# Inverse transform: channel halves split over the partition halves, one PSUM bank per image for the turned modes, and a re-laid column table

A Trainium2 kernel in raw Bass, reviewed for correctness before it was run.

## The reference

~~~python
import numpy as np
import jax
import jax.numpy as jnp
def _softmax(x, axis=-1):
    return jax.nn.softmax(x, axis=axis)
def _gelu(x):
    return jax.nn.gelu(x, approximate=True)
def _silu(x):
    return jax.nn.silu(x)
def _sigmoid(x):
    return jax.nn.sigmoid(x)
def _layernorm(x, axis=-1, eps=1e-05):
    m = jnp.mean(x, axis=axis, keepdims=True)
    v = jnp.var(x, axis=axis, keepdims=True)
    return (x - m) / jnp.sqrt(v + eps)
def _scatter_add(tgt, idx, src, axis=0):
    return tgt.at[idx].add(src)
def _segment_sum(src, seg, n):
    return jax.ops.segment_sum(src, seg, n)
kernel_name = 'mk_conv_seq_d2_conv_nchw64_r2_2a6a9c'
def setup_inputs(seed: int=0):
    np.random.seed(seed)
    _w = jnp.asarray
    def _rec_inputs():
        import jax
        import jax.numpy as jnp
        _gk = jax.random.key(seed)
        x = -0.000125 + 0.9999 * jax.random.normal(jax.random.fold_in(_gk, 1), (8, 32, 128, 128), jnp.float32)
        return x
    x = _rec_inputs()
    def _L0_conv_setup():
        import jax, jax.numpy as jnp
        import numpy as np
        K = 3
        D = 1
        G = 8
        BN_EPS = 1e-05
        key = jax.random.key(seed)
        ks = jax.random.split(key, 8)
        N, C, H, W = (8, 32, 128, 128)
        k2 = K * K
        x = jax.random.normal(ks[0], (N, C, H, W), jnp.float32)
        conv_w = jax.random.normal(ks[1], (G * k2, C), jnp.float32) * (2.0 / C) ** 0.5
        bn_gamma = jnp.ones((G * k2,), jnp.float32)
        bn_beta = jnp.zeros((G * k2,), jnp.float32)
        bn_mean = jax.random.normal(ks[2], (G * k2,), jnp.float32) * 0.01
        bn_var = jax.random.uniform(ks[3], (G * k2,), jnp.float32, 0.5, 1.5)
        lamb_l = jax.random.normal(ks[4], (C,), jnp.float32) * 0.1
        lamb_h = jax.random.normal(ks[5], (C,), jnp.float32) * 0.1
        inside_all = jax.random.normal(ks[6], (C, 1, 1), jnp.float32) * 0.1
        return {'x': x, 'conv_w': conv_w, 'bn_gamma': bn_gamma, 'bn_beta': bn_beta, 'bn_mean': bn_mean, 'bn_var': bn_var, 'lamb_l': lamb_l, 'lamb_h': lamb_h, 'inside_all': inside_all}
    _L0_conv_all = _L0_conv_setup()
    _L0_conv_in = {k: v for k, v in _L0_conv_all.items() if k in ('conv_w', 'bn_gamma', 'bn_beta', 'bn_mean', 'bn_var', 'lamb_l', 'lamb_h', 'inside_all')}
    del _L0_conv_all
    def _L1_conv_setup():
        import jax, jax.numpy as jnp
        import numpy as np
        from jax import lax
        CUTOFF = 0.25
        SIGMA = 1.0
        RADIUS = 4
        def _gauss_kernel(sigma=SIGMA, radius=RADIUS):
            x = np.arange(-radius, radius + 1, dtype=np.float32)
            k = np.exp(-0.5 * (x / sigma) ** 2)
            return jnp.asarray(k / k.sum())
        def _blur_axis(x, axis, kernel):
            r = (kernel.shape[0] - 1) // 2
            pad = [(0, 0)] * x.ndim
            pad[axis] = (r, r)
            xp = jnp.pad(x, pad, mode='edge')
            out = jnp.zeros_like(x)
            for i in range(kernel.shape[0]):
                out = out + kernel[i] * lax.slice_in_dim(xp, i, i + x.shape[axis], axis=axis)
            return out
        def gaussian_smoothing_4d(x):
            k = _gauss_kernel().astype(x.dtype)
            for ax in range(4):
                x = _blur_axis(x, ax, k)
            return x
        def dht_2d(x):
            return (jnp.fft.fftn(x, axes=(2, 3)).real - jnp.fft.fftn(jnp.flip(x, axis=(2, 3)), axes=(2, 3)).imag).astype(x.dtype)
        def _neg_k(a):
            return jnp.roll(jnp.flip(a, axis=(-2, -1)), shift=(1, 1), axis=(-2, -1))
        def compl_mul2d(x1, x2):
            x1n, x2n = (_neg_k(x1), _neg_k(x2))
            e = lambda a, b: jnp.einsum('bixy,ioxy->boxy', a, b)
            return 0.5 * (e(x1, x2) - e(x1n, x2n) + e(x1, x2n) + e(x1n, x2))
        key = jax.random.key(seed)
        k1, k2 = jax.random.split(key)
        B, Cin, Cout, H, W, M1, M2 = (16, 32, 32, 64, 64, 20, 20)
        x = jax.random.normal(k1, (B, Cin, H, W), dtype=jnp.float32)
        scale = 1.0 / (Cin * Cout)
        w1 = scale * jax.random.uniform(k2, (Cin, Cout, M1, M2), dtype=jnp.float32)
        return {'x': x, 'w1': w1}
    _L1_conv_all = _L1_conv_setup()
    _L1_conv_in = {k: v for k, v in _L1_conv_all.items() if k in ('w1',)}
    del _L1_conv_all
    return {'x': x, 'L0_conv_conv_w': _L0_conv_in['conv_w'], 'L0_conv_bn_gamma': _L0_conv_in['bn_gamma'], 'L0_conv_bn_beta': _L0_conv_in['bn_beta'], 'L0_conv_bn_mean': _L0_conv_in['bn_mean'], 'L0_conv_bn_var': _L0_conv_in['bn_var'], 'L0_conv_lamb_l': _L0_conv_in['lamb_l'], 'L0_conv_lamb_h': _L0_conv_in['lamb_h'], 'L0_conv_inside_all': _L0_conv_in['inside_all'], 'L1_conv_w1': _L1_conv_in['w1']}
def reference(x, L0_conv_conv_w, L0_conv_bn_gamma, L0_conv_bn_beta, L0_conv_bn_mean, L0_conv_bn_var, L0_conv_lamb_l, L0_conv_lamb_h, L0_conv_inside_all, L1_conv_w1):
    import jax
    import jax.numpy as jnp
    def _L0_conv_ref(x, conv_w, bn_gamma, bn_beta, bn_mean, bn_var, lamb_l, lamb_h, inside_all):
        import jax, jax.numpy as jnp
        import numpy as np
        K = 3
        D = 1
        G = 8
        BN_EPS = 1e-05
        N, C, H, W = x.shape
        k2 = K * K
        pooled = x.mean(axis=(2, 3))
        lf = pooled @ conv_w.T
        lf = (lf - bn_mean) * (bn_gamma / jnp.sqrt(bn_var + BN_EPS)) + bn_beta
        lf = jnp.tanh(lf).reshape(N, G, 1, k2, 1)
        p = D * (K - 1) // 2
        xp = jnp.pad(x, ((0, 0), (0, 0), (p, p), (p, p)), mode='reflect')
        patches = jnp.stack([xp[:, :, i * D:i * D + H, j * D:j * D + W] for i in range(K) for j in range(K)], axis=2)
        xu = patches.reshape(N, G, C // G, k2, H * W)
        low_part = jnp.sum(xu * lf, axis=3).reshape(N, C, H, W)
        gap = x.mean(axis=(2, 3), keepdims=True)
        out_low = (low_part * (inside_all + 1.0) - inside_all * gap) * lamb_l[None, :, None, None]
        out_high = x * (lamb_h[None, :, None, None] + 1.0)
        return out_low + out_high
    def _L1_conv_ref(x, w1):
        import jax, jax.numpy as jnp
        import numpy as np
        from jax import lax
        CUTOFF = 0.25
        SIGMA = 1.0
        RADIUS = 4
        def _gauss_kernel(sigma=SIGMA, radius=RADIUS):
            x = np.arange(-radius, radius + 1, dtype=np.float32)
            k = np.exp(-0.5 * (x / sigma) ** 2)
            return jnp.asarray(k / k.sum())
        def _blur_axis(x, axis, kernel):
            r = (kernel.shape[0] - 1) // 2
            pad = [(0, 0)] * x.ndim
            pad[axis] = (r, r)
            xp = jnp.pad(x, pad, mode='edge')
            out = jnp.zeros_like(x)
            for i in range(kernel.shape[0]):
                out = out + kernel[i] * lax.slice_in_dim(xp, i, i + x.shape[axis], axis=axis)
            return out
        def gaussian_smoothing_4d(x):
            k = _gauss_kernel().astype(x.dtype)
            for ax in range(4):
                x = _blur_axis(x, ax, k)
            return x
        def dht_2d(x):
            return (jnp.fft.fftn(x, axes=(2, 3)).real - jnp.fft.fftn(jnp.flip(x, axis=(2, 3)), axes=(2, 3)).imag).astype(x.dtype)
        def _neg_k(a):
            return jnp.roll(jnp.flip(a, axis=(-2, -1)), shift=(1, 1), axis=(-2, -1))
        def compl_mul2d(x1, x2):
            x1n, x2n = (_neg_k(x1), _neg_k(x2))
            e = lambda a, b: jnp.einsum('bixy,ioxy->boxy', a, b)
            return 0.5 * (e(x1, x2) - e(x1n, x2n) + e(x1, x2n) + e(x1n, x2))
        B, _, H, W = x.shape
        Cout, M1, M2 = (w1.shape[1], w1.shape[2], w1.shape[3])
        x_ht = dht_2d(x)
        out_ht = jnp.zeros((B, Cout, H, W), dtype=x.dtype)
        out_ht = out_ht.at[:, :, :M1, :M2].set(compl_mul2d(x_ht[:, :, :M1, :M2], w1))
        y = dht_2d(out_ht) / (H * W)
        y = gaussian_smoothing_4d(y)
        freqs = jnp.fft.fftfreq(W)
        mask = (jnp.abs(freqs) <= CUTOFF).astype(y.dtype)
        return y * mask
    def _gn(v, G=32, eps=1e-05):
        B_, C_, H_, W_ = v.shape
        g = v.reshape(B_, G, C_ // G, H_, W_)
        m = jnp.mean(g, axis=(2, 3, 4), keepdims=True)
        s = jnp.var(g, axis=(2, 3, 4), keepdims=True)
        return ((g - m) / jnp.sqrt(s + eps)).reshape(v.shape)
    def _ln_c(v, eps=1e-06):
        m = jnp.mean(v, axis=1, keepdims=True)
        s = jnp.var(v, axis=1, keepdims=True)
        return (v - m) / jnp.sqrt(s + eps)
    def _ln_t(v, eps=1e-05):
        m = jnp.mean(v, axis=-1, keepdims=True)
        s = jnp.var(v, axis=-1, keepdims=True)
        return (v - m) / jnp.sqrt(s + eps)
    def _to_tokens(v):
        B_, C_, H_, W_ = v.shape
        return v.reshape(B_, C_, H_ * W_).transpose(0, 2, 1)
    def _from_tokens(t, like):
        B_, C_, H_, W_ = like.shape
        return t.transpose(0, 2, 1).reshape(B_, C_, H_, W_)
    x = _L0_conv_ref(x, L0_conv_conv_w, L0_conv_bn_gamma, L0_conv_bn_beta, L0_conv_bn_mean, L0_conv_bn_var, L0_conv_lamb_l, L0_conv_lamb_h, L0_conv_inside_all)
    x = _L1_conv_ref(x, L1_conv_w1)
    return x
_drawn_inputs = setup_inputs
def setup_inputs(seed=0):
    import zlib
    import numpy as np
    out = dict(_drawn_inputs(seed))
    spreads = {'L0_conv_bn_gamma': (1.0, 0.6), 'L0_conv_bn_beta': (0.0, 0.443)}
    factors = {'L0_conv_conv_w': 73.255,
     'L0_conv_bn_mean': 138.973,
     'L0_conv_bn_var': 200.0,
     'L0_conv_inside_all': 8.0}
    for name, (base, spread) in spreads.items():
        noise = np.random.default_rng([zlib.crc32(name.encode()), seed]).standard_normal(out[name].shape)
        drawn = base * np.exp(spread * noise) if base else spread * noise
        out[name] = jnp.asarray(drawn.astype(out[name].dtype))
    for name, factor in factors.items():
        out[name] = (out[name] * factor).astype(out[name].dtype)
    return out
~~~

## The kernel before

This version passed the check below.

Parts that the change does not touch are left out, as marked.

~~~python
from contextlib import ExitStack
import numpy as np
import concourse.bass as bass
from concourse import mybir
N, C, H = 8, 32, 128
MODES = 20
GROUPS, TAPS = 8, 9
J, Q, S = 4, 3, 2
PHI = 6
B10 = 10
SLOTS = 16
KINDS = 32
FRQ = S * PHI
PLANE = FRQ * B10
NINT, NCOL, NROW = 2 * PLANE, 2 * FRQ * 8, S * 2 * 4 * B10
NCOEF = NINT + NCOL + NROW
NT = TAPS + 2
NTG = GROUPS * TAPS
NLOG = NTG + 2
TERMS = 6
BLURRED = 6
NCOLS = N + N - BLURRED
GRP = PHI * B10
HALF = 33
NW = 2 * HALF
NF = MODES + 1
TRIPLES = 12
BPAD = 32
REACH = 4
LOWER = 12
O_TW = 0
O_LH = O_TW + NW
O_TURN = O_LH + 3 * H
O_BT = O_TURN + S * Q * C
NINV = O_BT + N * N
O_ONE = 0
O_M1 = O_ONE + 1
O_M2 = O_M1 + C
O_M3 = O_M2 + C
O_SEL = O_M3 + C
NTAP = O_SEL + 128
P_L, P_H, P_IN = 0, C, 2 * C
P_GAMMA = 3 * C
P_BETA, P_MEAN, P_VAR = P_GAMMA + 1, P_GAMMA + 2, P_GAMMA + 3
NPAR = P_GAMMA + 4
def frequency(s, j, q):
    a = min(Q * j + q, MODES // 2)
    return a if s == 0 else (MODES - a) % MODES
def column(s, b):
    return b if s == 0 else (MODES - b) % MODES
def channel(p):
    m, hs, g, k = p // 16, p // 8 % 2, p // 4 % 2, p % 4
    return 16 * m + 8 * hs + 2 * k + g
def gaussian():
    k = np.exp(-0.5 * np.arange(-REACH, REACH + 1, dtype=np.float32) ** 2)
    return (k / k.sum()).astype(np.float64)
def blur_matrix(n):
    k = gaussian()
    m = np.zeros((n, n))
    for o in range(n):
        for i in range(2 * REACH + 1):
            m[o, min(max(o + i - REACH, 0), n - 1)] += k[i]
    return m
def forward_tables():
    th = 2 * np.pi / H
# ... lines 66 to 70 left out
    for ipar in range(2):
        for at in (0, 14):
            for r in range(2):
                lt[:, 0, ipar, at + r] = diff[r]
        for s in range(S):
            for f in range(PHI):
                a = frequency(s, 2 * ipar + f // Q, f % Q)
                lt[:, 0, ipar, 2 + s * PHI + f] = np.cos(th * a * (h + 0.5))
                lt[:, 1, ipar, 2 + s * PHI + f] = np.sin(th * a * (h + 0.5))
    lt = lt.reshape(H // 2, 2, 64)
    lt = np.concatenate([lt, lt], 0)
    t2 = np.zeros((2, H, S, 2, KINDS))
    for s in range(S):
        for jj in range(2):
# ... lines 85 to 89 left out
            for r in range(2):
                t2[0, :, s, jj, 20 + 2 * r], t2[1, :, s, jj, 21 + 2 * r] = diff[r], -diff[r]
    t2 = t2.reshape(2, 4, 32, S, 64).transpose(0, 2, 1, 3, 4).reshape(64, 4 * S * 64)
    t2 = np.concatenate([t2, t2], 0)
    inner = np.zeros((4, NT, 2, S, PHI, B10))
    cols = np.zeros((4, NT, 2, S, PHI, 8))
    rows = np.zeros((4, NT, S, 2, 2, 2, B10))
    basis = np.zeros((4, 4, S, PHI, B10))
    for cl in range(4):
        ipar, jj = cl // 2, cl % 2
        for s in range(S):
# ... lines 101 to 107 left out
            for di in (-1, 0, 1):
                for dj in (-1, 0, 1):
# ... lines 110 to 113 left out
                    if dj:
                        r, sign = (0, 1) if dj < 0 else (1, -1)
                        for at, z in [(2 * r, np.exp(1j * al * di))] + (
                                [(4 + (0 if di < 0 else 2) + r, np.exp(0.5j * al * di))] if di else []):
                            plus, minus = z.real + z.imag, z.real - z.imag
                            cols[cl, t, 0, s, :, at], cols[cl, t, 1, s, :, at] = plus, -sign * minus
                            if at < 4:
                                cols[cl, t, 0, s, :, at + 1], cols[cl, t, 1, s, :, at + 1] = minus, sign * plus
                    if di:
                        r, sign = (0, 1) if di < 0 else (1, -1)
                        z = np.exp(1j * be * dj)
                        plus, minus = z.real + z.imag, z.real - z.imag
# ... lines 126 to 128 left out
    for table in (inner, cols, rows):
        table[:, TAPS] = table[:, TAPS // 2]
    a_part = inner.reshape(4, NT, NINT)
    b_part = np.concatenate([cols.reshape(4, NT, NCOL), rows.reshape(4, NT, NROW)], 2)
    coef = np.concatenate([a_part, b_part[[1, 0, 3, 2]]], 2)
    basis = np.repeat(basis.reshape(4, 4 * PLANE), C, axis=0)
    return lt.reshape(H, 128), t2, coef, basis
def inverse_table():
    th = 2 * np.pi / H
    h = np.arange(H)
    kept = np.concatenate([np.arange(HALF), np.arange(H - HALF, H)])
    tw = np.zeros((2, 2, BPAD, H))
    for row in range(MODES + 1):
        b = row % MODES
        tw[0, 0, row], tw[0, 1, row] = np.cos(th * h * b), -np.sin(th * h * (b + 1))
        tw[1, 0, row], tw[1, 1, row] = -np.sin(th * h * b), -np.cos(th * h * (b + 1))
    rows = blur_matrix(H)
    tw = (tw.reshape(128, H) @ rows.T)[:, kept] * (0.5 / (H * H))
    tw[:, HALF] = 0
    lh = np.zeros((3, 128, H))
    for s in range(3):
        for a in range(MODES + 1):
            lh[s, s * NF + a] = rows @ np.cos(th * h * a)
            lh[s, 64 + s * NF + a] = rows @ np.sin(th * h * a)
    wide = np.zeros((128, NINV), np.float32)
    order = np.arange(C).reshape(C // 2, 2).T.reshape(-1)
    wide[:, O_TW:O_LH] = tw
    wide[:, O_LH:O_TURN] = lh.reshape(3, 128, H // 2, 2).transpose(1, 0, 3, 2).reshape(128, -1)
    for s in range(S):
        for q in range(Q):
            at = O_TURN + (s * Q + (q if s == 0 else Q - 1 - q)) * C
            wide[q * C:(q + 1) * C, at:at + C] = blur_matrix(C).T[:, order]
    wide[:, O_BT:] = blur_matrix(N).T.reshape(1, -1)
    return wide
def tap_table():
    t, g = np.arange(NTG) // GROUPS, np.arange(NTG) % GROUPS
    own = np.array([channel(p) // (C // GROUPS) for p in range(C)])
    table = np.zeros((NLOG, NTAP), np.float32)
    table[:, O_ONE] = 1
    table[:NTG, O_M1:O_M2] = g[:, None] == own[None]
    table[NTG, O_M2:O_M3] = 1
    table[NTG + 1, O_M3:O_SEL] = -1
    pick = np.zeros((NLOG, 4, 32), np.float32)
    pick[np.arange(NTG), :, t] = 1
    pick[NTG, :, TAPS] = 1
    pick[NTG + 1, :, TAPS + 1] = 1
    table[:, O_SEL:] = pick.reshape(NLOG, 128)
    return table
def hartley_conv_kernel(nc, x, lt_in, t2_in, coef_in, basis_in, inv_in, tap_in, params, conv_wt, mix_w, out):
    fp32 = mybir.dt.float32
    ALU = mybir.AluOpType
    ACT = mybir.ActivationFunctionType
    AX = mybir.AxisListType
    HC = C // 2
    def view(ap, *dims):
        return bass.AP(tensor=ap.tensor, offset=ap.offset, ap=[ap.ap[0], *[list(d) for d in dims]])
    ctx = ExitStack()
    with ctx:
        def sb(name, shape):
            return ctx.enter_context(nc.sbuf_tensor(name, shape, fp32))
        def sem(name):
            return ctx.enter_context(nc.semaphore(name))
        RING = 3
        x_ring = sb("x_ring", [H, RING, HC, 2, H])
        k_lt = sb("k_lt", [H, 128])
        k_t2 = sb("k_t2", [H, 4, S, 64])
        k_coef = sb("k_coef", [128, NCOEF])
        k_basis = sb("k_basis", [128, 4, PLANE])
        k_inv = sb("k_inv", [128, NINV])
        k_tap = sb("k_tap", [NLOG, NTAP])
        par = sb("par", [NLOG, NPAR])
        conv_sb = sb("conv_sb", [C, NTG])
        w_sb = sb("w_sb", [128, S * GRP, C])
        y_sb = sb("y_sb", [128, 2, 4, KINDS, HC])
        data = sb("data", [128, 2, SLOTS, KINDS])
        bn = sb("bn", [NLOG, 7])
        gain = sb("gain", [NLOG, 8, C])
        spreads = sb("spreads", [NLOG, C])
        tanh_sb = sb("tanh_sb", [NLOG, 1])
        taps_by_c = sb("taps_by_c", [NLOG, C])
        kb = sb("kb", [128, C])
        row_coef = sb("row_coef", [128, NROW])
        row_prod = sb("row_prod", [128, S, 2, 2, 2 * B10])
        row_half = sb("row_half", [128, S, 2, 2, B10])
        row_fn = sb("row_fn", [128, S, 2, B10])
        col_prod = sb("col_prod", [128, 2 * FRQ, 8])
        terms = sb("terms", [128, 2, PLANE, TERMS])
        xht = sb("xht", [128, 2, PLANE])
        spread = sb("spread", [128, N, PLANE])
        acc = sb("acc", [128, N, PLANE])
        eo = sb("eo", [128, GRP, 3, N])
        eo_raw = sb("eo_raw", [128, 2, GRP, 3])
        idle = sb("idle", [128, 256])
        mixin = sb("mixin", [128, GRP, 3, NCOLS, 4])
        mixed = sb("mixed", [Q * C, 2, S, NCOLS, 2, BPAD])
        modes = sb("modes", [128, 2, (C + 2) * NF + 1])
        cols = sb("cols", [128, 2, TRIPLES, NW])
        rows = sb("rows", [128, 2, C // 2, 2, H])
        ps = ctx.enter_context(nc.psum_tensor("ps", [128, 8, 512], fp32))
        lt_here, t2_here, taps_here, coef_here, inv_here = map(
            sem, ("lt_here", "t2_here", "taps_here", "coef_here", "inv_here"))
        weights_here = [sem(f"weights_here{i}") for i in range(2)]
        x_here = [[sem(f"x_here{u}_{hs}") for hs in range(2)] for u in range(RING)]
        idle_ready, setup, root_done, spreads_done = map(sem, ("idle_ready", "setup", "root_done", "spreads_done"))
        s1_done, y_done, s2_done, d_done = map(sem, ("s1_done", "y_done", "s2_done", "d_done"))
        logit_done, tanh_done, taps_done, sel_done, kb_done, coef_done = map(
            sem, ("logit_done", "tanh_done", "taps_done", "sel_done", "kb_done", "coef_done"))
        row_coef_done, row_step, row_done, col_step, terms_done, xht_done = map(
            sem, ("row_coef_done", "row_step", "row_done", "col_step", "terms_done", "xht_done"))
        spread_done, acc_done, eo_done, raw_done, raw_step = map(
            sem, ("spread_done", "acc_done", "eo_done", "raw_done", "raw_step"))
        zeroed, placed_act, placed_dve, mix_done, mixed_act, mixed_dve, shares_done = map(
            sem, ("zeroed", "placed_act", "placed_dve", "mix_done", "mixed_act", "mixed_dve", "shares_done"))
        gaps_zero, turned, modes_act, modes_dve, t_done, cols_act, cols_dve = map(
            sem, ("gaps_zero", "turned", "modes_act", "modes_dve", "t_done", "cols_act", "cols_dve"))
        f_done, rows_act, rows_dve = map(sem, ("f_done", "rows_act", "rows_dve"))
        out_done = [sem(f"out_done{i}") for i in range(2)]
        B_S2, B_COEF = 4, 6
        LOGIT, SELECT, QFN = 400, 416, 256
        B_TURN, B_T, B_F, B_MIX = 1, 3, (5, 6, 7), 4
        def inv(offset, *dims):
            return view(k_inv[:, offset:offset + 1], *dims)
        block = ctx.enter_context(nc.Block())
        CHUNKS = [(s, r, 6 if s == 0 else 5) for s in range(3) for r in range(2)]
        PLACED = (1, 1, 2, 2, 3, 3)
        ROUND = 3
        SHARES = {n: sum(1 for m in (6, 7) if blur_matrix(N)[n, m]) for n in range(N)}
        def shares_until(n):
            return sum(SHARES[i] for i in range(n + 1))
        @block.sync
        def _(sp):
            by_pair = x.rearrange("n (k g) h w -> n k (g h w)", g=2).rearrange("n k (q e) -> n q k e", e=2 * H)
            def load(n, hs):
# ... lines 262 to 264 left out
                for m in range(2):
                    k = slice(8 * m + 4 * hs, 8 * m + 4 * hs + 4)
                    sp.dma_start(x_ring[:, u, k, :, :].rearrange("q k r w -> q k (r w)"),
                                 by_pair[n, :, k, :]).then_inc(x_here[u][hs], 16)
# ... lines 269 to 276 left out
            load(1, 1)
            for quad in range(4):
                sp.dma_start(k_coef[32 * quad:32 * quad + NT, :], coef_in[quad]).then_inc(coef_here, 16)
            sp.dma_start(k_basis[:, :, :].rearrange("p f m -> p (f m)"), basis_in).then_inc(coef_here, 16)
            load(2, 0)
            load(2, 1)
            sp.dma_start(k_inv[:, :], inv_in).then_inc(inv_here, 16)
            part = S * GRP // 2
            for n in range(3, N):
                for hs in range(2):
                    load(n, hs)
                if n in (4, 5):
                    cut = slice((n - 4) * part, (n - 3) * part)
                    sp.dma_start(w_sb[:, cut, :], mix_w[:, cut, :]).then_inc(weights_here[n - 4], 16)
            out_pair = out.rearrange("n (k g) h w -> n k (g h w)", g=2).rearrange("n k (q e) -> n q k e", e=2 * H)
# ... lines 292 to 302 left out
        def _(pe):
# ... lines 304 to 307 left out
            def stage1(n, hs, r):
# ... lines 309 to 318 left out
                if r == 1:
                    last.then_inc(s1_done, 1)
            def stage2(n):
                u = n % 2
# ... lines 323 to 328 left out
                for s in range(S):
                    for wb in range(4):
                        for ipar in range(2):
                            for m in range(2):
                                at = 16 * ipar + 8 * s
                                last = mm(ps[64 * ipar:64 * ipar + 64, B_S2 + m, 128 * s:128 * s + 128],
                                          k_t2[64 * m:64 * m + 64, wb, s, :],
                                          y_sb[64 * m:64 * m + 64, u, wb, at:at + 8, :],
                                          start=(wb == 0), stop=(wb == 3))
                last.then_inc(s2_done, 1)
            def logits(n):
                if n == 0:
                    pe.wait_ge(taps_here, 48)
                pe.wait_ge(d_done, n + 1)
                mm(ps[0:NTG, B_S2, LOGIT:LOGIT + 1], conv_sb[:, :], data[0:C, n % 2, 2, 0:1],
                   start=True, stop=True).then_inc(logit_done, 1)
            def select(n):
                pe.wait_ge(taps_done, n + 1)
                mm(ps[:, B_S2 + 1, SELECT:SELECT + C], k_tap[:, O_SEL:], taps_by_c[:, :],
                   start=True, stop=True).then_inc(sel_done, 1)
            def coefficients(n):
                if n == 0:
# ... lines 351 to 355 left out
                for cl in range(4):
                    mm(ps[32 * cl:32 * cl + 32, B_COEF, 0:NINT], kb[32 * cl:32 * cl + NT, :],
                       k_coef[32 * cl:32 * cl + NT, 0:NINT], start=True, stop=True)
                for cl in range(4):
                    r = 32 * (cl ^ 1)
                    last = mm(ps[32 * cl:32 * cl + 32, B_COEF + 1, 0:NCOL + NROW], kb[r:r + NT, :],
                              k_coef[r:r + NT, NINT:], start=True, stop=True)
                last.then_inc(coef_done, 1)
            pe.wait_ge(idle_ready, 1)
            keep_busy(4)
# ... lines 366 to 390 left out
            keep_busy(4)
            for half in weights_here:
                pe.wait_ge(half, 16)
            pe.wait_ge(zeroed, 2)
            pe.wait_ge(placed_act, 3)
            pe.wait_ge(placed_dve, 2)
            for hi in range(2):
                for bh in range(2):
                    for b in range(5 * bh, 5 * bh + 5):
                        for q in range(Q):
                            at = (b % 5) * 8 * NCOLS
                            grp = (hi * Q + q) * B10 + b
                            for s in range(S):
                                last = mm(ps[q * C:(q + 1) * C, B_MIX + 2 * hi + bh, at:at + 8 * NCOLS],
                                          w_sb[:, s * GRP + grp, :], mixin[:, grp, 1 - s:3 - s, :, :],
                                          start=(s == 0), stop=(s == 1))
                    last.then_inc(mix_done, 1)
            def turn(n):
                if n >= 1:
                    pe.wait_ge(modes_act, n)
                    pe.wait_ge(modes_dve, n)
                if SHARES[n]:
                    pe.wait_ge(shares_done, shares_until(n))
                for s in range(S):
                    for j in range(J):
                        here = [q for q in range(Q) if (Q * j + q <= MODES // 2 if s == 0
                                                        else 0 < Q * j + q < MODES // 2)]
                        a = Q * j + here[0] if s == 0 else MODES - (Q * j + here[-1])
                        first = here[0] if s == 0 else Q - 1 - here[-1]
                        size = len(here) * C
                        for quad in range(4):
                            to = a + quad % 2
                            bank, slot = (0, to) if to < LOWER else (1, to - LOWER)
                            at = O_TURN + (s * Q + first) * C
                            last = mm(ps[32 * quad:32 * quad + 32, B_TURN + bank, slot * C:slot * C + size],
                                      mixed[:, j % 2, s, n, j // 2, :], k_inv[0:Q * C, at:at + size],
                                      start=True, stop=True)
                last.then_inc(turned, 1)
            def await_modes(n):
                pe.wait_ge(modes_act, n + 1)
                pe.wait_ge(modes_dve, n + 1)
                if n >= 1:
                    pe.wait_ge(cols_act, n)
                    pe.wait_ge(cols_dve, n)
            def to_columns(n, u):
                for t in range(TRIPLES):
                    first = t // 6 * HC + t % 6 * 3
                    for half in (slice(0, 64), slice(64, 128)):
                        last = mm(ps[half, B_T + t // 6, (t % 6) * NW:(t % 6 + 1) * NW],
                                  modes[half, u, first * NF:first * NF + 64],
                                  k_inv[half, O_TW:O_TW + NW], start=True, stop=True)
                    if t in (5, TRIPLES - 1):
                        last.then_inc(t_done, 1)
            def to_rows(n, u, part, next_columns=False):
                if part == 0:
                    pe.wait_ge(cols_act, n + 1)
                    pe.wait_ge(cols_dve, n + 1)
                for k in range(3 * part, 3 * part + 3):
                    s, r, nt = CHUNKS[k]
                    if k >= 3:
                        pe.wait_ge(rows_dve if k % 2 == 0 else rows_act, n * ROUND + PLACED[k - 3])
                    elif n >= 1:
                        pe.wait_ge(rows_dve if k % 2 == 0 else rows_act, (n - 1) * ROUND + PLACED[k + 3])
                    if k == 2 and next_columns:
                        await_modes(n + 1)
                    for g in range(2):
                        last = mm(ps[64 * g:64 * g + 64, B_F[k % 3], 0:nt * NW],
                                  inv(O_LH + s * H + r * H // 2, (1, H // 2)),
                                  cols[:, u, 6 * g:6 * g + nt, :], start=True, stop=True)
                    last.then_inc(f_done, 1)
            pe.wait_ge(gaps_zero, 1)
            pe.wait_ge(mixed_dve, 2)
            pe.wait_ge(mixed_act, 2)
            turn(0)
            keep_busy(2)
            await_modes(0)
            to_columns(0, 0)
            turn(1)
            for n in range(N):
                to_rows(n, n % 2, 0, next_columns=n + 1 < N)
                if n + 1 < N:
                    to_columns(n + 1, (n + 1) % 2)
                if n + 2 < N:
                    turn(n + 2)
                to_rows(n, n % 2, 1)
        def place_modes(copy, bank, u):
            lo, size = (0, LOWER) if bank == 0 else (LOWER, NF - LOWER)
            return copy(view(modes[:, u, lo:lo + 1], (NF, C), (1, size)),
                        view(ps[:, B_TURN + bank, 0:1], (1, C), (C, size)))
        def place_rows(copy, k, u):
            s, r, nt = CHUNKS[k]
            return copy(view(rows[:, u, s, r, 0:1], (3 * 2 * H, nt), (H - HALF, 2), (1, HALF)),
                        view(ps[:, B_F[k % 3], 0:1], (NW, nt), (HALF, 2), (1, HALF)))
        def unmix(copy, hi, bh):
            src = view(ps[0:Q * C, B_MIX + 2 * hi + bh, 0:1], (2, 2 * NCOLS), (1, 2), (8 * NCOLS, 5))
            copy(view(mixed[:, hi, 0, 0, 0, 5 * bh:5 * bh + 1], (BPAD, 2 * NCOLS), (B10, 2), (1, 5)), src)
            top = MODES - 5 * bh
            src = view(ps[0:Q * C, B_MIX + 2 * hi + bh, 4 * NCOLS:4 * NCOLS + 1],
                       (2, 2 * NCOLS), (1, 2), (8 * NCOLS, 5))
            return copy(view(mixed[:, hi, 1, 0, 0, top:top + 1], (BPAD, 2 * NCOLS), (-B10, 2), (-1, 5)), src)
        def place_blurred(copy, cl):
            part = slice(C * cl, C * cl + C)
            return copy(view(mixin[part, 0, 0, 0, cl:cl + 1], (4 * NCOLS, 3 * GRP), (4, N)),
                        view(eo[part, 0, 0, 0:1], (N, 3 * GRP), (1, N)))
        def place_raw(copy, i, cl):
            part = slice(C * cl, C * cl + C)
            return copy(view(mixin[part, 0, 0, N + i, cl:cl + 1], (4 * NCOLS, 3 * GRP)),
                        view(eo_raw[part, i, 0, 0:1], (1, 3 * GRP)))
        @block.scalar
        def _(act):
            def spread_taps(n):
                act.wait_ge(logit_done, n + 1)
                act.wait_ge(tanh_done, n + 1)
                nc.scalar.activation(tanh_sb[0:NTG, :], ps[0:NTG, B_S2, LOGIT:LOGIT + 1], ACT.Tanh,
                                     bias=bn[0:NTG, 1:2], scale=bn[0:NTG, 0:1]).then_inc(tanh_done, 1)
                act.wait_ge(tanh_done, n + 2)
                nc.scalar.mul(taps_by_c[:, :], spreads[:, :], tanh_sb[:, 0:1]).then_inc(taps_done, 1)
            def keep_kb(n):
                act.wait_ge(sel_done, n + 1)
                nc.scalar.copy(kb[:, :], ps[:, B_S2 + 1, SELECT:SELECT + C]).then_inc(kb_done, 1)
            def keep_row_coef(n):
                act.wait_ge(coef_done, n + 1)
                if n >= 1:
                    act.wait_ge(row_step, 3 * n - 2)
                nc.scalar.copy(row_coef[:, :], ps[:, B_COEF + 1, NCOL:NCOL + NROW]).then_inc(row_coef_done, 1)
            act.wait_ge(setup, 1)
            nc.scalar.activation(bn[:, 3:4], bn[:, 2:3], ACT.Sqrt).then_inc(root_done, 1)
            act.wait_ge(taps_here, 48)
            nc.scalar.copy(tanh_sb[:, :], k_tap[:, O_ONE:O_ONE + 1]).then_inc(tanh_done, 1)
            act.wait_ge(spreads_done, 2)
            for n in range(N + 1):
# ... lines 522 to 526 left out
            keep_row_coef(N - 1)
            act.wait_ge(eo_done, 3)
            act.wait_ge(zeroed, 2)
            for cl in range(4):
                last = place_blurred(nc.scalar.copy, cl)
            last.then_inc(placed_act, 1)
            for i in range(2):
                act.wait_ge(raw_done, 3 * i + 3)
                for cl in range(2):
                    last = place_raw(nc.scalar.copy, i, cl)
                last.then_inc(placed_act, 1)
            for i in range(2):
                act.wait_ge(mix_done, 2 * i + 1)
                unmix(nc.scalar.copy, i, 0).then_inc(mixed_act, 1)
            def modes_step(n, u):
                act.wait_ge(turned, n + 1)
                if n >= 2:
                    act.wait_ge(t_done, n * 2 - 2)
                place_modes(nc.scalar.copy, 0, u).then_inc(modes_act, 1)
            def cols_step(n, u):
                act.wait_ge(t_done, n * 2 + 1)
                nc.scalar.copy(cols[:, u, 0:6, :], ps[:, B_T, 0:6 * NW]).then_inc(cols_act, 1)
            def rows_step(n, chunks):
                if n >= 2 and chunks[0] < 3:
                    act.wait_ge(out_done[n % 2], n // 2 * 48)
                for k in chunks:
                    act.wait_ge(f_done, n * 6 + k + 1)
                    place_rows(nc.scalar.copy, k, n % 2).then_inc(rows_act, 1)
            modes_step(0, 0)
            cols_step(0, 0)
            modes_step(1, 1)
            for n in range(N):
                rows_step(n, (0, 2))
                if n + 1 < N:
                    cols_step(n + 1, (n + 1) % 2)
                if n + 2 < N:
                    modes_step(n + 2, n % 2)
                rows_step(n, (4,))
        @block.vector
        def _(dve):
            tt, tr, stt = nc.vector.tensor_tensor, nc.vector.tensor_reduce, nc.vector.scalar_tensor_tensor
            nc.vector.memset(idle[:, :], 0.5).then_inc(idle_ready, 1)
            def setup_taps():
                dve.wait_ge(taps_here, 48)
                nc.vector.tensor_scalar(bn[:, 2:3], par[:, P_VAR:P_VAR + 1], 1e-5, None, ALU.add).then_inc(setup, 1)
                nc.vector.tensor_scalar(gain[:, 0, :], par[:, P_IN:P_IN + C], 1.0, None, ALU.add)
                nc.vector.tensor_scalar(gain[:, 1, :], par[:, P_H:P_H + C], 1.0, None, ALU.add)
                tt(gain[:, 2, :], par[:, P_IN:P_IN + C], par[:, P_L:P_L + C], ALU.mult).then_inc(setup, 1)
                dve.wait_ge(setup, 2)
# ... lines 576 to 583 left out
                dve.wait_ge(root_done, 1)
                nc.vector.reciprocal(bn[:, 4:5], bn[:, 3:4]).then_inc(setup, 1)
                dve.wait_ge(setup, 5)
                tt(bn[:, 5:6], bn[:, 4:5], par[:, P_GAMMA:P_GAMMA + 1], ALU.mult).then_inc(setup, 1)
                dve.wait_ge(setup, 6)
                tt(bn[:, 6:7], bn[:, 5:6], par[:, P_MEAN:P_MEAN + 1], ALU.mult)
                nc.vector.tensor_scalar(bn[:, 0:1], bn[:, 5:6], 1.0 / (H * H), None, ALU.mult).then_inc(setup, 1)
                dve.wait_ge(setup, 7)
                tt(bn[:, 1:2], par[:, P_BETA:P_BETA + 1], bn[:, 6:7], ALU.subtract).then_inc(spreads_done, 1)
            def turn_rows(n, hs):
                dve.wait_ge(s1_done, 2 * n + hs + 1)
                if n >= 2:
                    dve.wait_ge(s2_done, n - 1)
                nc.vector.transpose(view(y_sb[:, n % 2, 0, 0, 8 * hs:8 * hs + 1], (1, 8), (KINDS * HC, 4), (HC, 32)),
                                    view(ps[:, 2 * hs, 0:1], (1, 1024))).then_inc(y_done, 1)
            def turn_columns(n):
                dve.wait_ge(s2_done, n + 1)
                if n >= 2:
                    dve.wait_ge(row_step, 3 * (n - 2) + 1)
                nc.vector.transpose(data[:, n % 2, :, :].rearrange("p a k -> p (a k)"),
                                    view(ps[:, B_S2, 0:1], (HC, SLOTS), (512, 2), (1, HC))).then_inc(d_done, 1)
            def products(n):
                u = n % 2
                dve.wait_ge(coef_done, n + 1)
                coef = lambda bank, at, *dims: view(ps[:, B_COEF + bank, at:at + 1], *dims)
                here = lambda slot, kind, *dims: view(data[:, u, slot, kind:kind + 1], *dims)
                tt(view(terms[:, u, 0, 0:1], (1, 2), (TERMS * B10, FRQ), (TERMS, B10)),
                   here(2, 0, (B10, 2), (KINDS, FRQ), (1, B10)), coef(0, 0, (PLANE, 2), (B10, FRQ), (1, B10)), ALU.mult)
                dve.wait_ge(row_coef_done, n + 1)
                tt(view(col_prod[:, 0, 0:1], (8 * FRQ, 2), (8, FRQ), (1, 4)), here(2, 20, (0, 2), (KINDS, FRQ), (1, 4)),
                   coef(1, 0, (8 * FRQ, 2), (8, FRQ), (1, 4)), ALU.mult)
                tt(view(col_prod[:, 0, 4:5], (8, 2 * FRQ), (2, 2), (1, 2)), here(0, 20, (0, 2 * FRQ), (KINDS, 2), (2, 2)),
                   coef(1, 4, (8, 2 * FRQ), (2, 2), (1, 2)), ALU.mult).then_inc(col_step, 1)
                dve.wait_ge(col_step, 2 * n + 1)
# ... lines 618 to 628 left out
            def raw(n):
# ... lines 630 to 637 left out
                for cl in (2, 3):
                    last = place_raw(nc.vector.tensor_copy, i, cl)
                last.then_inc(placed_dve, 1)
            turn_rows(0, 0)
            turn_rows(0, 1)
            setup_taps()
            for n in range(1, N):
                if n >= 2:
                    products(n - 2)
                turn_rows(n, 0)
                if n >= 2:
                    total(n - 2)
                turn_columns(n - 1)
                turn_rows(n, 1)
            products(N - 2)
            turn_columns(N - 1)
            total(N - 2)
            raw(N - 2)
            products(N - 1)
            total(N - 1)
            raw(N - 1)
            for quad in range(4):
                bank, slot = (1, NF - 1 - LOWER) if quad % 2 == 0 else (0, 0)
                last = nc.vector.memset(ps[32 * quad:32 * quad + 32, B_TURN + bank, slot * C:slot * C + C], 0.0)
            last.then_inc(gaps_zero, 1)
            for i in range(2):
                dve.wait_ge(mix_done, 2 * i + 2)
                unmix(nc.vector.tensor_copy, i, 1).then_inc(mixed_dve, 1)
            weight = blur_matrix(N)
            def shares(n):
                for i in range(NCOLS - N):
                    if weight[n, BLURRED + i]:
                        if n == 2 or i == 1:
                            dve.wait_ge(mixed_act, 2)
                            dve.wait_ge(mixed_dve, 2)
                        if i == 1:
                            dve.wait_ge(shares_done, shares_until(n) - 1)
                        there = view(mixed[:, 0, 0, n, 0, 0:1], (NCOLS * 2 * BPAD, 4), (1, 2 * BPAD))
                        stt(there, view(mixed[:, 0, 0, N + i, 0, 0:1], (NCOLS * 2 * BPAD, 4), (1, 2 * BPAD)),
                            float(weight[n, BLURRED + i]), there, op0=ALU.mult, op1=ALU.add).then_inc(shares_done, 1)
            def modes_step(n, u):
                dve.wait_ge(turned, n + 1)
                if n >= 2:
                    dve.wait_ge(t_done, n * 2 - 2)
                place_modes(nc.vector.tensor_copy, 1, u).then_inc(modes_dve, 1)
            def cols_step(n, u):
                dve.wait_ge(t_done, n * 2 + 2)
                nc.vector.tensor_copy(cols[:, u, 6:TRIPLES, :],
                                      ps[:, B_T + 1, 0:(TRIPLES - 6) * NW]).then_inc(cols_dve, 1)
            def rows_step(n, chunks):
                if n >= 2 and chunks[0] < 3:
                    dve.wait_ge(out_done[n % 2], n // 2 * 48)
                for k in chunks:
                    dve.wait_ge(f_done, n * 6 + k + 1)
                    place_rows(nc.vector.tensor_copy, k, n % 2).then_inc(rows_dve, 1)
            modes_step(0, 0)
            cols_step(0, 0)
            modes_step(1, 1)
            shares(2)
            for n in range(N):
                rows_step(n, (1,))
                if n + 1 < N:
                    cols_step(n + 1, (n + 1) % 2)
# ... lines 701 to 706 left out
        def _(pool):
            tt = nc.gpsimd.tensor_tensor
            nc.gpsimd.memset(mixin[:, :, :, :, :], 0.0)
            nc.gpsimd.memset(mixed[:, :, :, :, :, :], 0.0)
            nc.gpsimd.memset(modes[:, :, :], 0.0).then_inc(zeroed, 1)
            def border_rows(n):
                u = n % 2
# ... lines 714 to 716 left out
                for s in range(S):
                    at = 0 if s == 0 else 14
                    last = tt(view(row_prod[:, s, 0, 0, 0:1], (4 * B10, 2), (2 * B10, 2), (1, 2 * B10)),
                              view(data[:, u, at, 0:1], (0, 2), (KINDS, 2), (1, 2 * B10)),
                              view(row_coef[:, s * 8 * B10:s * 8 * B10 + 1], (4 * B10, 2), (2 * B10, 2), (1, 2 * B10)), ALU.mult)
                last.then_inc(row_step, 1)
                pool.wait_ge(row_step, 3 * n + 1)
                tt(view(row_half[:, 0, 0, 0, 0:1], (2 * B10, 4), (1, 2 * B10)),
# ... lines 725 to 730 left out
                for s in range(S):
                    last = tt(view(terms[:, u, s * GRP, 4:5], (1, 2), (TERMS * B10, PHI), (TERMS, B10)),
                              view(k_basis[:, 2, s * GRP:s * GRP + 1], (PLANE, 2), (B10, PHI), (1, B10)),
                              view(row_fn[:, s, 0, 0:1], (B10, 2), (0, PHI), (1, B10)), ALU.mult)
                last.then_inc(row_done, 1)
            def blur(n):
                lo, hi = max(n - REACH, 0), min(n + REACH, N - 1) + 1
                pool.wait_ge(xht_done, n + 1)
                src = view(xht[:, n % 2, 0:1], (0, hi - lo), (1, PLANE))
                weight = view(k_inv[:, O_BT + n * N + lo:O_BT + n * N + lo + 1], (1, hi - lo), (0, PLANE))
                if n == 0:
                    pool.wait_ge(inv_here, 16)
                    tt(acc[:, lo:hi, :], src, weight, ALU.mult).then_inc(acc_done, 1)
                    return
                pool.wait_ge(acc_done, n)
                tt(spread[:, lo:hi, :], src, weight, ALU.mult).then_inc(spread_done, 1)
                pool.wait_ge(spread_done, n)
                tt(acc[:, lo:hi, :], acc[:, lo:hi, :], spread[:, lo:hi, :], ALU.add).then_inc(acc_done, 1)
            nc.gpsimd.memset(acc[:, REACH + 1:, :], 0.0)
            for n in range(N):
# ... lines 751 to 762 left out
def kernel(**inputs):
# ... lines 764 to 800 left out
    args = [nc.dram_tensor(k, a.shape, mybir.dt.from_np(a.dtype), kind="ExternalInput").ap()
            for k, a in arrays.items()]
    out = nc.dram_tensor("out", (N, C, H, H), mybir.dt.float32, kind="ExternalOutput").ap()
# ... lines 804 to 807 left out
~~~

## The change

The turned modes used to hold all 32 channels twice, once in each partition half, over two PSUM banks per image. The change puts the 16 even-ordered channels on partitions 0-63 and the 16 odd-ordered ones on 64-127, so one image fits in one bank and two images alternate between banks 1 and 2. Both trigonometric kinds of the column table are stored side by side and repeated on both partition halves, so each half of `modes` is multiplied by each kind. ScalarE and VectorE then each copy one partition half of the turned modes, and half as many columns are streamed and copied per image.

~~~diff
--- before.py
+++ after.py
@@ -26,11 +26,10 @@
 NF = MODES + 1
 TRIPLES = 12
 BPAD = 32
 REACH = 4
-LOWER = 12
 O_TW = 0
-O_LH = O_TW + NW
+O_LH = O_TW + 2 * NW
 O_TURN = O_LH + 3 * H
 O_BT = O_TURN + S * Q * C
 NINV = O_BT + N * N
 O_ONE = 0
@@ -151,9 +150,10 @@
             lh[s, s * NF + a] = rows @ np.cos(th * h * a)
             lh[s, 64 + s * NF + a] = rows @ np.sin(th * h * a)
     wide = np.zeros((128, NINV), np.float32)
     order = np.arange(C).reshape(C // 2, 2).T.reshape(-1)
-    wide[:, O_TW:O_LH] = tw
+    kinds = tw.reshape(2, 64, NW).transpose(1, 0, 2).reshape(64, 2 * NW)
+    wide[:, O_TW:O_LH] = np.concatenate([kinds, kinds], 0)
     wide[:, O_LH:O_TURN] = lh.reshape(3, 128, H // 2, 2).transpose(1, 0, 3, 2).reshape(128, -1)
     for s in range(S):
         for q in range(Q):
             at = O_TURN + (s * Q + (q if s == 0 else Q - 1 - q)) * C
@@ -220,9 +220,9 @@
         eo_raw = sb("eo_raw", [128, 2, GRP, 3])
         idle = sb("idle", [128, 256])
         mixin = sb("mixin", [128, GRP, 3, NCOLS, 4])
         mixed = sb("mixed", [Q * C, 2, S, NCOLS, 2, BPAD])
-        modes = sb("modes", [128, 2, (C + 2) * NF + 1])
+        modes = sb("modes", [128, 2, (HC + 2) * NF + 1])
         cols = sb("cols", [128, 2, TRIPLES, NW])
         rows = sb("rows", [128, 2, C // 2, 2, H])
         ps = ctx.enter_context(nc.psum_tensor("ps", [128, 8, 512], fp32))
         lt_here, t2_here, taps_here, coef_here, inv_here = map(
@@ -405,26 +405,26 @@
                                           w_sb[:, s * GRP + grp, :], mixin[:, grp, 1 - s:3 - s, :, :],
                                           start=(s == 0), stop=(s == 1))
                     last.then_inc(mix_done, 1)
             def turn(n):
-                if n >= 1:
-                    pe.wait_ge(modes_act, n)
-                    pe.wait_ge(modes_dve, n)
+                if n >= 2:
+                    pe.wait_ge(modes_act, n - 1)
+                    pe.wait_ge(modes_dve, n - 1)
                 if SHARES[n]:
                     pe.wait_ge(shares_done, shares_until(n))
                 for s in range(S):
                     for j in range(J):
                         here = [q for q in range(Q) if (Q * j + q <= MODES // 2 if s == 0
                                                         else 0 < Q * j + q < MODES // 2)]
                         a = Q * j + here[0] if s == 0 else MODES - (Q * j + here[-1])
                         first = here[0] if s == 0 else Q - 1 - here[-1]
-                        size = len(here) * C
+                        size = len(here) * HC
                         for quad in range(4):
-                            to = a + quad % 2
-                            bank, slot = (0, to) if to < LOWER else (1, to - LOWER)
-                            at = O_TURN + (s * Q + first) * C
-                            last = mm(ps[32 * quad:32 * quad + 32, B_TURN + bank, slot * C:slot * C + size],
-                                      mixed[:, j % 2, s, n, j // 2, :], k_inv[0:Q * C, at:at + size],
+                            slot = a + quad % 2
+                            at = O_TURN + (s * Q + first) * C + quad // 2 * HC
+                            last = mm(ps[32 * quad:32 * quad + 32, B_TURN + n % 2, slot * HC:slot * HC + size],
+                                      mixed[:, j % 2, s, n, j // 2, :],
+                                      view(k_inv[0:Q * C, at:at + 1], (C, len(here)), (1, HC)),
                                       start=True, stop=True)
                 last.then_inc(turned, 1)
             def await_modes(n):
                 pe.wait_ge(modes_act, n + 1)
@@ -432,16 +432,19 @@
                 if n >= 1:
                     pe.wait_ge(cols_act, n)
                     pe.wait_ge(cols_dve, n)
             def to_columns(n, u):
-                for t in range(TRIPLES):
-                    first = t // 6 * HC + t % 6 * 3
-                    for half in (slice(0, 64), slice(64, 128)):
-                        last = mm(ps[half, B_T + t // 6, (t % 6) * NW:(t % 6 + 1) * NW],
-                                  modes[half, u, first * NF:first * NF + 64],
-                                  k_inv[half, O_TW:O_TW + NW], start=True, stop=True)
-                    if t in (5, TRIPLES - 1):
-                        last.then_inc(t_done, 1)
+                for t in range(TRIPLES // 2):
+                    first = 3 * t * NF
+                    for half in range(2):
+                        part = slice(64 * half, 64 * half + 64)
+                        for kind in range(2):
+                            at = O_TW + kind * NW
+                            last = mm(ps[64 * kind:64 * kind + 64, B_T + half, t * NW:(t + 1) * NW],
+                                      modes[part, u, first:first + 64], k_inv[part, at:at + NW],
+                                      start=True, stop=True)
+                        if t == TRIPLES // 2 - 1:
+                            last.then_inc(t_done, 1)
             def to_rows(n, u, part, next_columns=False):
                 if part == 0:
                     pe.wait_ge(cols_act, n + 1)
                     pe.wait_ge(cols_dve, n + 1)
@@ -472,12 +475,12 @@
                     to_columns(n + 1, (n + 1) % 2)
                 if n + 2 < N:
                     turn(n + 2)
                 to_rows(n, n % 2, 1)
-        def place_modes(copy, bank, u):
-            lo, size = (0, LOWER) if bank == 0 else (LOWER, NF - LOWER)
-            return copy(view(modes[:, u, lo:lo + 1], (NF, C), (1, size)),
-                        view(ps[:, B_TURN + bank, 0:1], (1, C), (C, size)))
+        def place_modes(copy, half, n):
+            part = slice(64 * half, 64 * half + 64)
+            return copy(view(modes[part, n % 2, 0:1], (NF, HC), (1, NF)),
+                        view(ps[part, B_TURN + n % 2, 0:1], (1, HC), (HC, NF)))
         def place_rows(copy, k, u):
             s, r, nt = CHUNKS[k]
             return copy(view(rows[:, u, s, r, 0:1], (3 * 2 * H, nt), (H - HALF, 2), (1, HALF)),
                         view(ps[:, B_F[k % 3], 0:1], (NW, nt), (HALF, 2), (1, HALF)))
@@ -541,9 +544,9 @@
             def modes_step(n, u):
                 act.wait_ge(turned, n + 1)
                 if n >= 2:
                     act.wait_ge(t_done, n * 2 - 2)
-                place_modes(nc.scalar.copy, 0, u).then_inc(modes_act, 1)
+                place_modes(nc.scalar.copy, 0, n).then_inc(modes_act, 1)
             def cols_step(n, u):
                 act.wait_ge(t_done, n * 2 + 1)
                 nc.scalar.copy(cols[:, u, 0:6, :], ps[:, B_T, 0:6 * NW]).then_inc(cols_act, 1)
             def rows_step(n, chunks):
@@ -656,10 +659,11 @@
             products(N - 1)
             total(N - 1)
             raw(N - 1)
             for quad in range(4):
-                bank, slot = (1, NF - 1 - LOWER) if quad % 2 == 0 else (0, 0)
-                last = nc.vector.memset(ps[32 * quad:32 * quad + 32, B_TURN + bank, slot * C:slot * C + C], 0.0)
+                slot = NF - 1 if quad % 2 == 0 else 0
+                last = nc.vector.memset(view(ps[32 * quad:32 * quad + 32, B_TURN, slot * HC:slot * HC + 1],
+                                             (512, 2), (1, HC)), 0.0)
             last.then_inc(gaps_zero, 1)
             for i in range(2):
                 dve.wait_ge(mix_done, 2 * i + 2)
                 unmix(nc.vector.tensor_copy, i, 1).then_inc(mixed_dve, 1)
@@ -678,9 +682,9 @@
             def modes_step(n, u):
                 dve.wait_ge(turned, n + 1)
                 if n >= 2:
                     dve.wait_ge(t_done, n * 2 - 2)
-                place_modes(nc.vector.tensor_copy, 1, u).then_inc(modes_dve, 1)
+                place_modes(nc.vector.tensor_copy, 1, n).then_inc(modes_dve, 1)
             def cols_step(n, u):
                 dve.wait_ge(t_done, n * 2 + 2)
                 nc.vector.tensor_copy(cols[:, u, 6:TRIPLES, :],
                                       ps[:, B_T + 1, 0:(TRIPLES - 6) * NW]).then_inc(cols_dve, 1)
~~~

## The check

The check is the build for the chip, then a run in the instruction-level simulator with its race detector on. The run must end, and the outputs must be finite and agree with the reference within bounds. The ways it can end:

A. it passes
B. a data race: two accesses to the same memory (SBUF, PSUM or DRAM) that nothing orders, a PSUM bank conflict among them
C. a semaphore race: a wait that different increments can meet, or an increment or clear that is not ordered with a wait and can change what the wait sees
D. deadlock or hang: instructions wait on each other for ever, whether the build finds the cycle, the simulator stops, or the run times out
E. NaN or inf turns up in an output or on the way
F. wrong values: finite, but they differ from the reference by more than the check allows
G. a read of memory that was never written or still holds another tile's data, or an access out of bounds
H. the build refuses the kernel: no space, an operand or instruction that the hardware rules do not allow, or a check of the builder such as low-precision accumulation
I. the chip stops the program with an error

## The review, before the run

**Bank reuse in `turn`.** Image n now writes only `B_TURN + n % 2`. The earlier user of that bank is `turn(n-2)`, read by `modes_step(n-2)`, which brings `modes_act` and `modes_dve` to n-1. The new guard `if n >= 2: pe.wait_ge(modes_act, n - 1)`, with its `modes_dve` twin, is exactly that count. In the loop, `await_modes(n + 1)` already precedes `turn(n + 2)`, so the looser wait cannot deadlock.

**Slots and gaps.**
- For s=0, `a` is 0, 3, 6, 9 with lengths 3, 3, 3, 2. For s=1 it is 18, 15, 12, 11 with lengths 2, 3, 3, 1.
- Even quads therefore fill slots 0-19 and odd quads 1-20. The missing slots are 20 and 0, which is what the memset picks.
- Its view `(512, 2), (1, HC)` covers banks 1 and 2, and `gaps_zero` is awaited before `turn(0)`.
- 21 × 16 = 336 columns fit in a bank of 512.
- Banks 1 and 2 were last read by VectorE's own `turn_rows`, and the `s2_done` wait in `turn_columns(N - 1)` covers those reads, since `stage2(N - 1)` waits for their `y_done`.

**Moving operand of `turn`.** `view(k_inv[...], (C, len(here)), (1, HC))` starts at `quad // 2 * HC`. `order` puts even channels first and odd ones second, so each quad pair gets one half. The product has len × 16 columns, matching `size`. A multi-dimensional moving operand with a flat output already exists in the mix matmul.

**`place_modes`.** The source is slot·16 + c and the destination is c·21 + slot, over 64 partitions. All 21 slots are copied. `n % 2` equals the old `u` at every call: (0,0), (1,1), (n+2, n%2).

**`to_columns`.**
- `first = 3*t*NF` reaches 315 at t=5, and 315+64 = 379 = (16+2)·21+1, the new row length.
- The two padding channels are zero from the memset of `modes`, covered by `zeroed`. The 64th column meets a zero row 63 of `lh`.
- `kinds` puts `tw[kind*64+p]` at column `kind*66`, and both halves hold a copy. Contraction runs over shift × 32 rows, matching quads (0,1) and (2,3).
- The output is bank `B_T + half`, column t·66, kind on the partition half. That is the same layout as before, so `cols` and `to_rows` need no change.

**`t_done` counts.** It still rises twice per image: after the last bank 3 matmul, then after the last bank 4 matmul. ScalarE waits 2n+1 and reads bank 3; VectorE waits 2n+2 and reads bank 4. For `modes` reuse, 2n-2 means both halves of image n-2 are finished. Bank 3/4 reuse is guarded by `cols_act` and `cols_dve` in `await_modes`.

**TensorE tiles.** Tiles (64,0) and (0,64) are new here, but `stage2` already uses all four combinations. The Trainium skill's PSUM page warns against different row tiles writing one bank and quadrant together. Here row tile 0 goes to bank 3 and row tile 64 to bank 4, so that case is avoided.

**Least trusted place.** ScalarE and VectorE now read the same bank at once in `modes_step`, with nothing ordering them. ScalarE takes partitions 0-63 and VectorE 64-127. The PSUM page of the Trainium skill puts the conflict at bank × 32-partition quadrant and measured different quadrants as clean, so these accesses are legal. Only a detector that ignores partitions would object. Their writes to `modes` are disjoint by partition, and TensorE waits on both semaphores.

**Other points.**
- The memset over two banks is a VectorE access inside one partition row. Cross-bank VectorE reads already pass in `turn_columns`; a cross-bank write is new, which leaves a small build risk.
- `k_inv` grows by 264 bytes per partition and `modes` shrinks by 2688, so space is not a concern.
- No visible use of `LOWER` remains.
- The `shares` ordering is untouched.
- The arithmetic is the same sums in the same precision.

Chances: A 88%, B 5%, C 1%, D 1%, E 0.5%, F 2%, G 1%, H 1%, I 0.5%.

Forecast: A

## The result

The version passed the check. It also gave the right result on a Trainium2 chip.

## Which parts matter

Each of these was run through the same check:

- the change without its part at lines 436 to 443 (from `for t in range(TRIPLES):`) of the kernel before: was refused by the build ("IndexError: slice (Some(336), Some(400), None) for dimension 2 is out of range [0, 379] for [128, 2, 379] /   line 805, in kernel: hartley_conv_kernel(nc, *args, out) /   line 302, in hartley_conv_kernel: @block.tensor")

## Why

The change holds because the layout, the table and the counts were moved together, and each reused bank keeps one clear order.

**Shrunken `modes` with the rewritten `to_columns`.** A row of `modes` is now (16+2)·21+1 = 379 long. The new loop's largest start is 3·5·21 = 315, and 315+64 = 379 is an exact fit. The run without the new loop decides this point. The old loop at t = 6 starts at 16·21 = 336 and asks for 336 to 400, and the build refused it with "slice (Some(336), Some(400), None) for dimension 2 is out of range [0, 379]". No other part was left out in a run.

**Table against layout.** A partition half of `modes` now means a channel half, so each half needs both kinds of the table. `kinds` lays them side by side and `np.concatenate([kinds, kinds], 0)` gives both halves a copy. The result goes to `ps[64 * kind:64 * kind + 64, B_T + half, ...]`. That is the old arrangement: kind by partition half, channel half by bank. `cols_step` and `to_rows` therefore stay valid. Swapping `kind` and `half` in the output would mix the two, and the first `t_done` would then come before bank 3 is full (not run).

**Two engines reading one bank.** `modes_step` on ScalarE and on VectorE both wait for the same count of `turned` and, from n = 2, of `t_done`, and neither waits for the other, so they may read bank `B_TURN + n % 2` together. The Trainium skill's page "PSUM — Partial Sum Buffer" sets the conflict at bank × 32-partition quadrant. `part = slice(64 * half, 64 * half + 64)` gives each engine its own two quadrants. Keeping the old split by slots inside one bank would have put both engines on all four quadrants (not run).

**Row tiles in `to_columns`.** Contraction rows 0-63 write bank 3 and rows 64-127 write bank 4. `stage2` already does the same with `B_S2 + m`, in a version that passed.

**Bank reuse in `turn`.** Image n follows image n-2 in its bank, and `pe.wait_ge(modes_act, n - 1)` with its `modes_dve` twin is the exact count. In the present order the wait is already met. `turn(n + 2)` stands after `await_modes(n + 1)`, which waits for n+2, while the guard asks for n+1.

**Gaps.** Even quads fill slots 0-19 and odd quads 1-20. The memset zeroes slot 20 or slot 0 in both banks through `(512, 2), (1, HC)`. Clearing one bank only would leave old stage values in the gap of every odd image (not run). The two-bank write was accepted by the build.

**`t_done`.** Each image adds one after the last bank 3 matmul and one after the last bank 4 matmul. The waits for 2n+1, 2n+2 and 2n-2 keep their meaning.

The evidence does not settle whether the two engines ever read the bank at the same instant, how the simulator's detector divides a bank, or whether the version is faster.

## On a chip

The simulator pass alone left open whether ScalarE and VectorE may read one PSUM bank together on different quadrants; the PSUM rule given above says they may. The run on a Trainium2 chip gave the right result. One right result does not show that the two reads overlapped there, and no timing is shown.

## The review in hindsight

The forecast was right. The deciding step was to name the simultaneous reads in `modes_step` as the least trusted place and close them by quadrant, with `part = slice(64 * half, 64 * half + 64)`. Counting 315+64 = 379 against the new row length was the other firm step, and the run with the old loop shows that the build enforces that length. The build risk raised for the memset over two banks did not come true.

One point of the review was incomplete. It called the new wait in `turn` "exactly that count" and used `await_modes` only to exclude a deadlock. It could have added that the wait is always met already, so the bank order does not hang on it.

The phrase "half as many columns are streamed and copied per image" under The change needs care. It holds for the columns streamed in `turn` and for the columns of turned modes copied per image, 672 before and 336 now. `to_columns` still issues 24 matmuls of 66 columns. Each engine now copies 64 partitions in place of 128, but ScalarE's copy goes only from 384 to 336 elements per partition, and VectorE's from 288 to 336.

## What to carry to other kernels

When a buffer is halved by giving its partition halves different contents, recount every slice into it against the new length and follow the constant table that must now serve both halves. When two engines may access one PSUM bank at the same time, check that they split it by 32-partition quadrant, because a split by columns still conflicts. When one bank per image replaces two, repeat every one-time clear for each bank and recount the reuse wait at the new distance.
